# A change to a kernel

A Trainium2 kernel in raw Bass. Each change is traced through the code before it is run; then its result is given, and at the end why.

## The inputs

From the reference program:

~~~python
kernel_name = 'mk_macaron_d1_jaxref_r8_1b28fb'
~~~

The reference program's inputs, by name, type and shape:

~~~text
L0_attn_x: float32 [4, 512, 128]
L0_attn_in_proj_w: float32 [772, 128]
L0_attn_conv_w: float32 [512, 4]
L0_attn_conv_b: float32 [512]
L0_attn_dt_bias: float32 [4]
L0_attn_A_log: float32 [4]
L0_attn_D: float32 [4]
L0_attn_norm_w: float32 [256]
L0_attn_out_proj_w: float32 [128, 256]
L0_attn_ln_w: float32 [128]
L0_attn_ln_b: float32 [128]
L0_ffn_Wr: float32 [128, 8]
L0_ffn_br: float32 [8]
L0_ffn_W1: float32 [8, 128, 512]
L0_ffn_b1: float32 [8, 512]
L0_ffn_W2: float32 [8, 512, 128]
L0_ffn_b2: float32 [8, 128]
~~~

## The kernel

This version passes the check below. Parts that the changes do not touch are left out, as marked.

~~~python
import concourse.bass as bass
from concourse import mybir
from contextlib import ExitStack
F32 = mybir.dt.float32
BF16 = mybir.dt.bfloat16
I32 = mybir.dt.int32
U32 = mybir.dt.uint32
ALU = mybir.AluOpType
ACT = mybir.ActivationFunctionType
AX = mybir.AxisListType
ds = bass.ds
P = 128
BATCH, SEQ, D = 4, 512, 128
TOK = BATCH * SEQ
NT = TOK // P
NC = SEQ // P
NE, HID, KTOP = 8, 512, 2
HC = HID // P
NG = KTOP * NT
SLOT_TILES = NG + NE - 1
TRIO = 3
LAP = 2 * TRIO
TURNS = SLOT_TILES // LAP
assert LAP > SLOT_TILES - TURNS * LAP > 0
W1W = HID + HC
INNER, STATE, HEADS, HD, TAPS = 256, 128, 4, 64, 4
CONV = INNER + 2 * STATE
IC = INNER // P
VECS = NE * HC + CONV // P + IC
EPS = 1e-5
LEAST_DECAY = -100.0
RSQRT_SEED = float(0x5F3759DF)
Z0, DT0, X0 = 0, INNER, INNER + HEADS
WCOLS = 2 * INNER + 2 * STATE + HEADS
class Steps:
    def __init__(self, engine, sem):
        self.engine, self.sem, self.base, self.n, self.fixed = engine, sem, 0, 0, 0
    def done(self, instruction):
        instruction.then_inc(self.sem, 1)
        self.n += 1
    def settle(self):
        self.engine.wait_ge(self.sem, self.base + self.n)
    def link(self, instruction):
        self.done(instruction)
        self.settle()
    def enter(self, i, per):
        self.fixed = self.base + self.n
        self.base, self.n, self.per = self.fixed + i * per, 0, per
    def leave(self, count):
        assert self.n == self.per, (self.n, self.per)
        self.base, self.n = self.fixed + count * self.per, 0
BLOCKS = (2, 3, 0, 1, 4, 5)
def early(turn, u):
    return isinstance(turn, int) and turn * LAP + u < TRIO
def beyond(i, n):
    return not (isinstance(i, int) and i < n)
def in_steps(engine, ahead):
    def step(turn, u):
        for k in sorted(ahead, reverse=True):
            t, w = turn + (u + k) // LAP, (u + k) % LAP
            if not (isinstance(t, int) and t * LAP + w >= SLOT_TILES):
                ahead[k](t, w)
    for early_step in range(-max(ahead), 0):
        for k in sorted(ahead, reverse=True):
            if early_step + k >= 0:
                ahead[k](0, early_step + k)
# ... lines 67 to 73 left out
def tiles_of(u):
    return len(range(u, SLOT_TILES, LAP))
def row(tensor, t):
    return tensor[:, ds(t, 1), :].rearrange("p a c -> p (a c)")
def macaron_block(nc, x, in_proj_w, conv_w, conv_b, dt_bias, A_log, D_skip, norm_w, out_proj_w,
                  ln_w, ln_b, Wr, br, W1, b1, W2, b2, out):
    ctx = ExitStack()
    with ctx:
        def sb(name, shape, dt=F32):
            return ctx.enter_context(nc.sbuf_tensor(name, shape, dt))
        def sem(name):
            return ctx.enter_context(nc.semaphore(name))
        X = sb("X", [P, NT, D])
        XN = sb("XN", [P, NT, D])
        XNT = sb("XNT", [P, TOK])
# ... lines 89 to 96 left out
        WT = sb("WT", [P, WCOLS])
        out_rows = sb("out_rows", [P, INNER])
        WoT = sb("WoT", [P, IC, D])
        cw = sb("cw", [P, TAPS, TAPS])
# ... lines 101 to 108 left out
        lnb = sb("lnb", [P, D])
        ident = sb("ident", [P, P])
        ones = sb("ones", [P, P])
        upto = sb("upto", [P, P])
        after = sb("after", [P, P])
        before_bf = sb("before_bf", [P, P], BF16)
# ... lines 115 to 167 left out
        XG = [sb(f"XG{u}", [P, D]) for u in range(LAP)]
        XT = [sb(f"XT{u}", [P, P]) for u in range(TRIO)]
        W1B = [sb(f"W1B{u}", [P, W1W]) for u in range(TRIO)]
        H = [sb(f"H{u}", [P, HC, P]) for u in range(TRIO)]
        YS = [sb(f"YS{u}", [P, D]) for u in range(LAP)]
# ... lines 173 to 175 left out
        sp = [sb(f"sp{k}", [P, NT, HEADS]) for k in range(5)]
        dt = sb("dt", [P, NT, HEADS])
        la = sb("la", [P, NT, HEADS])
        decay = sb("decay", [P, 3, NT, HEADS])
        dtd = sb("dtd", [P, NT, HEADS])
        acc = [sb(f"acc{k}", [P, SEQ]) for k in range(TAPS)]
        conv = [sb(f"conv{k}", [P, SEQ]) for k in range(TAPS)]
        gz = Y12
        xdt = [sb(f"xdt{u}", [P, INNER]) for u in range(2)]
        xend = [sb(f"xend{u}", [P, INNER]) for u in range(2)]
        btok = [sb(f"btok{u}", [P, STATE]) for u in range(2)]
        gm = [sb(f"gm{u}", [P, P]) for u in range(2)]
        seg_rhs = [sb(f"seg_rhs{u}", [P, HEADS, P]) for u in range(2)]
        eseg = [sb(f"eseg{u}", [P, HEADS, P]) for u in range(2)]
        mix = [sb(f"mix{u}", [P, HEADS, P]) for u in range(2)]
        spare = sb("spare", [P, 1])
        S = sb("S", [P, INNER])
        S_kept = sb("S_kept", [P, INNER])
        yi = sb("yi", [P, INNER])
        yt = [sb(f"yt{u}", [P, INNER]) for u in range(2)]
        y2T = sb("y2T", [P, NC, IC, P])
        sq = [sb(f"sq{u}", [P, IC, P]) for u in range(2)]
        O = sb("O", [P, NT, D + 1])
        res, fin = Y1, Y2
        PS = [ctx.enter_context(nc.psum_tensor(f"PS{i}", [P, 512], F32)) for i in range(8)]
        xn_dram = nc.dram_tensor("xn_rows", [TOK, D], F32, kind="Internal").ap()
        y_dram = nc.dram_tensor("y_rows", [KTOP * TOK + SLOT_TILES * P, D], F32, kind="Internal").ap()
# ... lines 203 to 261 left out
        s_es = sem("s_es")
        s_xd = sem("s_xd")
        s_xe = sem("s_xe")
        s_gmm = sem("s_gmm")
        s_mix = sem("s_mix")
        s_yp = sem("s_yp")
        s_u = sem("s_u")
        s_S = sem("s_S")
        s_kept = sem("s_kept")
        s_yt = sem("s_yt")
        s_yT = sem("s_yT")
        s_y2 = sem("s_y2")
        s_sq = sem("s_sq")
        s_sqs = sem("s_sqs")
# ... lines 276 to 281 left out
        N_CONST = 10
        QUARTER = NG // 4
        EARLIER = NT - NC
        N_PARAMS = 12 + 2 * IC
        WR, PARAMS, WEIGHTS = 16 * 2, 16 * N_PARAMS, 16 * 3
        def wait_xn(engine, n, g):
            if g == 1:
                engine.wait_ge(s_xn[1], NC * (n + 1))
            else:
                engine.wait_ge(s_xn[0], NC * ((BATCH - 1) * n + max(g, 1)))
        @block.sync
        def _(sp_):
            for g in range(BATCH):
                sp_.dma_start(X[:, g * NC:(g + 1) * NC, :], xf[:, g * NC:(g + 1) * NC, :]).then_inc(s_x[g], 16)
            sp_.dma_start(WrS[:], Wr).then_inc(s_wr, 16)
            sp_.dma_start(BrS[:], br.partition_broadcast(P)).then_inc(s_wr, 16)
            params = [
                (vec_rows[0:NE * HC, :], b1.rearrange("e (c p) -> (e c) p", p=P)),
                (in_rows[:, 0:2, :], in_proj_w[0:INNER, :].rearrange("(c p) d -> p c d", p=P)),
                (in_rows[:, 2:6, :], in_proj_w[INNER:INNER + CONV, :].rearrange("(c p) d -> p c d", p=P)),
                (in_rows_dt[:], in_proj_w[INNER + CONV:INNER + CONV + HEADS, :]),
                (out_rows[:], out_proj_w),
                (cw[:], conv_w.rearrange("(c p) k -> p c k", p=P)),
                (vec_rows[NE * HC:NE * HC + TAPS, :], conv_b.rearrange("(c p) -> c p", p=P)),
                (vec_rows[NE * HC + TAPS:VECS, :], norm_w.rearrange("(c p) -> c p", p=P)),
                (dtb[:], dt_bias.partition_broadcast(P)), (alog[:], A_log.partition_broadcast(P)),
                (lnw[:], ln_w.partition_broadcast(P)), (lnb[:], ln_b.partition_broadcast(P)),
            ]
            params += [(Dch[k * HD:(k + 1) * HD, c:c + 1], D_skip[2 * c + k:2 * c + k + 1].partition_broadcast(HD))
                       for c in range(IC) for k in range(2)]
            assert len(params) == N_PARAMS
            for dst, src in params:
                sp_.dma_start(dst, src).then_inc(s_par, 16)
            for dst, src in (
                (W1S[:, :, 0:HID], W1.rearrange("e d h -> d e h")),
                (W2S[:].rearrange("p e c d -> p (e c) d"), W2.rearrange("e (c p) d -> p (e c) d", p=P)),
                (B2S[:], b2.partition_broadcast(P)),
            ):
                sp_.dma_start(dst, src).then_inc(s_w, 16)
            xn_v = xn_dram.rearrange("(t p) d -> p t d", p=P)
            y_v = y_dram[0:KTOP * TOK, :].rearrange("(k t p) d -> k p t d", p=P, k=KTOP)
            for layer in range(2):
                for g in range(BATCH):
                    wait_xn(sp_, 2 * layer, g)
                    sp_.dma_start(xn_v[:, g * NC:(g + 1) * NC, :], XN[:, g * NC:(g + 1) * NC, :]).then_inc(s_xnd, 16)
                for u in range(LAP):
                    sp_.wait_ge(s_sc[u], 16 * tiles_of(u) * (layer + 1))
                for g in (0, BATCH - 1, *range(1, BATCH - 1)):
                    for k, Y in enumerate((Y1, Y2)):
                        sp_.dma_start(Y[:, g * NC:(g + 1) * NC, :], y_v[k, :, g * NC:(g + 1) * NC, :]).then_inc(s_yl[g], 16)
            for g in range(BATCH):
                if g < BATCH - 1:
                    sp_.wait_ge(s_comb, 2 + g + 1)
                else:
                    sp_.wait_ge(s_comb_pool, 2)
                sp_.dma_start(of[:, g * NC:(g + 1) * NC, :], X[:, g * NC:(g + 1) * NC, :]).then_inc(s_out, 16)
            sp_.wait_ge(s_out, 16 * BATCH)
        def heads(ap):
            return ap.rearrange("p (h d) -> p h d", h=HEADS)
        def by_chunk(k, q):
            return (decay[:, k, ds(q, 1), :].rearrange("p a h -> p (a h)").unsqueeze(2)
                    .broadcast_to([P, HEADS, HD]))
        @block.gpsimd
        def _(pool):
            g = nc.gpsimd
            st = Steps(pool, s_pool)
            st.done(g.memset(ident[:], 0.0))
            st.done(g.memset(ones[:], 1.0))
            st.done(g.memset(upto[:], 1.0))
            st.done(g.memset(after[:], 1.0))
            st.done(g.memset(before_bf[:], 1.0))
            st.done(g.memset(ones_bf[:], 1.0))
            st.settle()
            g.affine_select(out=ident[:], in_=ident[:], compare_op=ALU.not_equal, fill=1.0, base=0,
                            pattern=[[-1, P]], channel_multiplier=1).then_inc(s_const, 1)
            g.affine_select(out=upto[:], in_=upto[:], compare_op=ALU.is_ge, fill=0.0, base=0,
                            pattern=[[1, P]], channel_multiplier=-1).then_inc(s_const, 1)
            g.affine_select(out=after[:], in_=after[:], compare_op=ALU.is_gt, fill=0.0, base=0,
                            pattern=[[-1, P]], channel_multiplier=1).then_inc(s_const, 1)
            g.affine_select(out=before_bf[:], in_=before_bf[:], compare_op=ALU.is_gt, fill=0.0, base=0,
                            pattern=[[1, P]], channel_multiplier=-1).then_inc(s_const, 1)
            small = dict(allow_small_or_imprecise_dtypes=True)
            g.iota(iota_e[:], pattern=[[1, NE]], base=0, channel_multiplier=0, **small).then_inc(s_const, 1)
            g.iota(iota_t[:], pattern=[[P, NT]], base=0, channel_multiplier=0, **small).then_inc(s_const, 1)
            g.iota(iota_st[:], pattern=[[1, SLOT_TILES]], base=0, channel_multiplier=0, **small).then_inc(s_const, 1)
            g.iota(iota_p[:], pattern=[[0, 1]], base=0, channel_multiplier=1, **small).then_inc(s_const, 1)
            g.iota(slot_id[:], pattern=[[P, SLOT_TILES]], base=0, channel_multiplier=1, **small).then_inc(s_const, 1)
            g.iota(group_val[:], pattern=[[1, NG]], base=-NG, channel_multiplier=0, **small).then_inc(s_const, 1)
            g.iota(iota_a[:], pattern=[[1, SLOT_TILES], [0, NG]], base=0, channel_multiplier=0, **small).then_inc(s_iota, 1)
            g.iota(iota_b[:], pattern=[[1, P], [0, NG]], base=0, channel_multiplier=0, **small).then_inc(s_iota, 1)
            def experts(layer):
                pool.wait_ge(s_xnd, 16 * BATCH * (layer + 1))
                pool.wait_ge(s_rows, layer + 1)
                def gather(j):
                    u = j % LAP
                    if j >= LAP:
                        pool.wait_ge(s_xt, layer * SLOT_TILES + j - LAP + 1)
                    g.indirect_dma_start(out=XG[u][:], out_offset=None, in_=xn_dram,
                                         in_offset=bass.IndirectOffsetOnAxis(ap=rows_in[:, j:j + 1], axis=0)
                                         ).then_inc(s_gath[u], 16)
                def scatter(j):
                    u = j % LAP
                    pool.wait_ge(s_yc, layer * SLOT_TILES + j + 1)
                    g.indirect_dma_start(out=y_dram, in_=YS[u][:], in_offset=None,
                                         out_offset=bass.IndirectOffsetOnAxis(ap=rows_out[:, j:j + 1], axis=0)
                                         ).then_inc(s_sc[u], 16)
# ... lines 388 to 399 left out
            def mixer():
                def segments(q, u):
                    if beyond(q, 2):
                        pool.wait_ge(s_seg, q - 1)
                    g.tensor_tensor(seg_rhs[u][:], upto[:].unsqueeze(1).broadcast_to([P, HEADS, P]),
                                    row(la, q).unsqueeze(2).broadcast_to([P, HEADS, P]), ALU.mult).then_inc(s_segr, 1)
                def mixing(q, u):
                    pool.wait_ge(s_gmm, q + 1)
                    pool.wait_ge(s_es, q + 1)
                    if beyond(q, 2):
                        pool.wait_ge(s_yp, q - 1)
                    g.tensor_tensor(mix[u][:], eseg[u][:], gm[u][:].unsqueeze(1).broadcast_to([P, HEADS, P]),
                                    ALU.mult).then_inc(s_mix, 1)
                def squares(q, u):
                    pool.wait_ge(s_sq, q + 1)
                    g.tensor_tensor(sq[u][:, 0, :], sq[u][:, 0, :], sq[u][:, 1, :], ALU.add).then_inc(s_sqs, 1)
# ... lines 416 to 424 left out
                def batch(b, last_batch=False):
                    for c in range(NC):
                        q = b * NC + c
                        u = c % 2
                        if not (last_batch and c >= NC - 2):
                            segments(q + 2, u)
                        if beyond(q, 3):
                            squares(q - 3, 1 - u)
                        mixing(q, u)
                        if 0 < c < NC - 1:
                            pool.wait_ge(s_S, b * (NC - 1) + c)
                            g.tensor_tensor(heads(S_kept[:]), heads(S[:]), by_chunk(2, q), ALU.mult).then_inc(s_kept, 1)
                batch(0)
                with pool.Fori(1, BATCH - 1) as b:
                    batch(b)
                batch(BATCH - 1, True)
                for q in range(NT - 3, NT):
                    squares(q, q % 2)
            experts(0)
            mixer()
            experts(1)
        @block.tensor
        def _(pe):
            mm = nc.tensor.matmul
            def keep_busy(n):
                for _ in range(n):
                    mm(PS[0][:, 0:P], ident[:], ones[:], start=True, stop=True)
            def norm_project(n, rhs, width, besides=None):
                def small(g):
                    bank = PS[1 if g == BATCH - 1 and not besides else 2]
                    pe.wait_ge(s_xnt, BATCH * n + g + 1)
                    for t in range(g * NC, (g + 1) * NC):
                        last = mm(bank[:, t * width:(t + 1) * width], XNT[:, t * P:(t + 1) * P], rhs,
                                  start=True, stop=True)
                    if g == BATCH - 1 or (g == BATCH - 2 and not besides):
                        last.then_inc(s_small, 1)
                if n:
                    pe.wait_ge(s_near, n)
                    keep_busy(26 if n == 1 else 20)
                for groups in ((0, 1), (2, 3)) if besides else ((0, 1), (2,), (3,)):
                    for k in groups:
                        wait_xn(pe, n, k)
                        for c in range(NC):
                            last = nc.tensor.transpose(PS[3 + k][:, c * P:(c + 1) * P], XN[:, k * NC + c, :], ident[:])
                        last.then_inc(s_lnT, 1)
                    if besides and 0 in groups:
# ... lines 471 to 475 left out
            def weights():
                pe.wait_ge(s_par, PARAMS)
                for c in range(4):
                    nc.tensor.transpose(PS[6][:, c * P:(c + 1) * P], in_rows[:, c, :], ident[:])
                for c in range(2):
                    nc.tensor.transpose(PS[7][:, c * P:(c + 1) * P], in_rows[:, 4 + c, :], ident[:])
                nc.tensor.transpose(PS[7][:, 256:256 + HEADS], in_rows_dt[:], ident[0:HEADS, 0:HEADS])
                nc.tensor.transpose(PS[7][:, 260:260 + VECS], vec_rows[:], ident[0:VECS, 0:VECS])
                for c in range(IC):
                    last = nc.tensor.transpose(PS[5][:, c * P:(c + 1) * P], out_rows[:, c * P:(c + 1) * P], ident[:])
                last.then_inc(s_prep, 1)
            def experts(layer):
                pe.wait_ge(s_picks, layer + 1)
                mm(PS[3][:, 0:NT * NE], before_bf[:], picks_bf[:], start=True, stop=True)
                mm(PS[4][:, 0:NT * NE], ones_bf[:], picks_bf[:], start=True, stop=True).then_inc(s_cnt, 1)
                pe.wait_ge(s_w1s, 1)
                pe.wait_ge(s_ids, 2 * (layer + 1))
                for q in range(NG):
                    if q % QUARTER == 0:
                        pe.wait_ge(s_ob, 4 * layer + q // QUARTER + 1)
                    last = mm(PS[5][:, 0:2 * SLOT_TILES], onehot_b[:, :, q], rhs_ids[:, :, :, q],
                              start=(q == 0), stop=(q == NG - 1))
                last.then_inc(s_idp, 1)
# ... lines 499 to 501 left out
                def turned(turn, u):
                    j = turn * LAP + u
                    pe.wait_ge(s_gath[u], 16 * (layer * tiles_of(u) + turn + 1))
                    if not (early(turn, u) and u == 0):
                        pe.wait_ge(s_xtc, B0 + j)
                    nc.tensor.transpose(PS[0][:, 0:P], XG[u][:], ident[:]).then_inc(s_xt, 1)
                def up(turn, u):
                    j = turn * LAP + u
                    w = u % TRIO
                    pe.wait_ge(s_xtc, B0 + j + 1)
                    pe.wait_ge(s_w1, B0 + j + 1)
                    for half, ready in enumerate((s_upa, s_upb)):
                        for c in range(2):
                            h = 2 * half + c
                            last = mm(PS[2 + TRIO * half + w][:, c * P:(c + 1) * P], W1B[w][:, h * P:(h + 1) * P],
                                      XT[w][:], start=True, stop=True)
                        last.then_inc(ready, 1)
                def down(turn, u):
                    j = turn * LAP + u
                    w = u % TRIO
                    e = pe.value_load(te_i[0:1, ds(j, 1)], min_val=0, max_val=NE - 1)
                    pe.wait_ge(s_ra, B0 + j + 1)
                    pe.wait_ge(s_rb, B0 + j + 1)
                    if not (early(turn, u) and u == 0):
                        pe.wait_ge(s_yc, B0 + j)
                    for c in range(HC):
                        last = mm(PS[1][:, 0:D], H[w][:, c, :], W2S[:, ds(e, 1), c, :].rearrange("p a d -> p (a d)"),
                                  start=(c == 0), stop=(c == HC - 1))
                    last.then_inc(s_y, 1)
                in_steps(pe, {2: turned, 1: up, 0: down})
            def mixer():
                def project(n, m):
                    k = BLOCKS[m]
                    if m == 0 and not beyond(n, 1):
                        pe.wait_ge(s_xnt, BATCH + 1)
                    if m >= 2:
                        pe.wait_ge(s_cv, n * TAPS + (m - 1))
                    elif beyond(n, 1):
                        pe.wait_ge(s_silu, n * 6 - 1 + m)
                    w0 = X0 + k * P if k < TAPS else Z0 + (k - TAPS) * P
                    mm(PS[m % 2][:], WT[:, w0:w0 + P], XNT[:, ds(n * SEQ, SEQ)], start=True,
                       stop=True).then_inc(s_proj, 1)
                def segments(q, u):
                    pe.wait_ge(s_segr, q + 1)
                    if beyond(q, 1):
                        pe.wait_ge(s_es, q)
                    mm(PS[5][:], after[:], seg_rhs[u][:].rearrange("p h t -> p (h t)"), start=True,
                       stop=True).then_inc(s_seg, 1)
                def batch(b, last_batch=False):
                    first = isinstance(b, int) and b == 0
                    def s1(c):
                        q = b * NC + c
                        tile = slice(c * P, (c + 1) * P)
                        if c == 0:
                            pe.wait_ge(s_silu, b * 6 + TAPS)
                        if c:
                            pe.wait_ge(s_xe, b * (NC - 1) + c)
                        elif not first:
                            pe.wait_ge(s_xd, q)
                        for i in range(IC):
                            nc.tensor.transpose(PS[2][:, i * P:(i + 1) * P], conv[i][:, tile], ident[:])
                        mm(PS[2][:, 2 * P:3 * P], conv[2][:, tile], conv[3][:, tile], start=True,
                           stop=True).then_inc(s_tr, 1)
                        if c < NC - 1:
                            if not (first and c == 0):
                                pe.wait_ge(s_bt, b * (NC - 1) + c)
                            if not first and c == 0:
                                pe.wait_ge(s_oc, q - 2)
                            if not first and c == 2:
                                pe.wait_ge(s_oc, q - 3)
                            nc.tensor.transpose(PS[4][:, 2 * P:3 * P], conv[2][:, tile], ident[:]).then_inc(s_trb, 1)
                    def s2(c):
                        q = b * NC + c
                        tile = slice(c * P, (c + 1) * P)
                        u = c % 2
                        if not (first and c == 0):
                            pe.wait_ge(s_yt, q)
                        for i in range(IC):
                            mm(PS[6][:, i * P:(i + 1) * P], conv[i][:, tile], diagD[:, i, :], start=(i == 0),
                               stop=False, skip_group_check=True)
                        pe.wait_ge(s_mix, q + 1)
                        pe.wait_ge(s_xd, q + 1)
                        for h in range(HEADS):
                            last = mm(PS[6][:, h * HD:(h + 1) * HD], mix[u][:, h, :], xdt[u][:, h * HD:(h + 1) * HD],
                                      start=False, stop=True, skip_group_check=True)
                        if c:
                            pe.wait_ge(s_S, b * (NC - 1) + c)
                            last = mm(PS[6][:, INNER:2 * INNER], conv[3][:, tile], S[:], start=True, stop=True,
                                      skip_group_check=True)
                        last.then_inc(s_yp, 1)
                        if c < NC - 1:
                            pe.wait_ge(s_bt, b * (NC - 1) + c + 1)
                            pe.wait_ge(s_xe, b * (NC - 1) + c + 1)
                            if not (first and c == 0):
                                pe.wait_ge(s_S, b * (NC - 1) + c)
                            mm(PS[3][:, 0:INNER], btok[u][:], xend[u][:], start=True, stop=True).then_inc(s_u, 1)
                    def s3(c):
                        q = b * NC + c
                        pe.wait_ge(s_yt, q + 1)
                        if not (first and c == 0):
                            pe.wait_ge(s_y2, q)
                        for i in range(IC):
                            last = nc.tensor.transpose(PS[7][:, i * P:(i + 1) * P], yt[c % 2][:, i * P:(i + 1) * P], ident[:])
                        last.then_inc(s_yT, 1)
                    if first:
                        pe.wait_ge(s_la, 1)
                        flat = la[:].rearrange("p t h -> p (t h)")
                        for k, m in enumerate((upto, after, ones)):
                            last = mm(PS[3][:, k * NT * HEADS:(k + 1) * NT * HEADS], m[:], flat, start=True, stop=True)
                        last.then_inc(s_dec, 1)
                    s1(0)
                    if first:
                        segments(0, 0)
                    if not last_batch:
                        project(b + 1, 0)
                    if first:
                        segments(1, 1)
                        pe.wait_ge(s_dece, 1)
                    for c in range(NC):
                        if c + 1 < NC:
                            s1(c + 1)
                        if c == NC - 1 and not last_batch:
                            segments(b * NC + c + 2, c % 2)
                        s2(c)
                        if not last_batch:
                            project(b + 1, c + 1)
                        if c < (NC - 2 if last_batch else NC - 1):
                            segments(b * NC + c + 2, c % 2)
                        if c:
                            s3(c - 1)
                        if not (first and c < 2):
                            pe.wait_ge(s_bt, b * (NC - 1) + min(c + 2, NC - 1))
                            project_out(b * NC + c - 2, (c - 2) % NC)
                    if not last_batch:
                        project(b + 1, TAPS + 1)
                    s3(NC - 1)
                def project_out(q, c):
                    pe.wait_ge(s_y2, q + 1)
                    if beyond(q, 1):
                        pe.wait_ge(s_oc, q)
                    for i in range(IC):
                        mm(PS[4][:, 0:D], y2T[:, c, i, :], WoT[:, i, :], start=(i == 0), stop=(i == IC - 1))
                    pe.wait_ge(s_sqs, q + 1)
                    mm(PS[4][:, D:D + 1], sq[c % 2][:, 0, :], ones[:, 0:1], start=True, stop=True).then_inc(s_o, 1)
                norm_project(1, WT[:, DT0:DT0 + HEADS], HEADS, lambda m: project(0, m))
                for m in range(2, TAPS + 2):
                    project(0, m)
                batch(0)
                with pe.Fori(1, BATCH - 1) as b:
                    batch(b)
                batch(BATCH - 1, True)
                project_out(NT - 2, NC - 2)
                project_out(NT - 1, NC - 1)
# ... lines 655 to 664 left out
        def _(act):
            A = nc.scalar.activation
            st = Steps(act, s_act)
            def norm(n, g):
                act.wait_ge(s_rs, n + 1)
                if n == 1:
                    act.wait_ge(s_xnd, 16 * BATCH)
                for t in range(g * NC, (g + 1) * NC):
                    A(XN[:, t, :], X[:, t, :], ACT.Identity, bias=shift[:, t:t + 1],
                      scale=rs[:, t:t + 1]).then_inc(s_xn[1], 1)
            def norm_project(n, besides=None):
                norm(n, 1)
                for g in range(BATCH):
                    act.wait_ge(s_lnT, BATCH * n + g + 1)
                    A(XNT[:, g * SEQ:(g + 1) * SEQ], PS[3 + g][:], ACT.Copy).then_inc(s_xnt, 1)
                    if g == 1 and besides:
                        besides(0)
                        besides(1)
            def weights():
                act.wait_ge(s_prep, 1)
                act.wait_ge(s_par, PARAMS)
                st.done(A(WT[:, Z0:Z0 + INNER], PS[6][:, 0:INNER], ACT.Copy))
                st.done(A(WT[:, X0:X0 + INNER], PS[6][:, INNER:2 * INNER], ACT.Copy))
                st.done(A(WT[:, X0 + INNER:X0 + CONV], PS[7][:, 0:2 * P], ACT.Copy))
                st.done(A(WT[:, DT0:DT0 + HEADS], PS[7][:, 256:256 + HEADS], ACT.Copy))
                st.done(A(W1S[:, :, HID:W1W], PS[7][:, 260:260 + NE * HC].rearrange("p (e c) -> p e c", e=NE), ACT.Copy))
# ... lines 691 to 704 left out
                def weights_of(turn, u):
                    j = turn * LAP + u
                    w = u % TRIO
                    e = act.value_load(te_i[0:1, ds(j, 1)], min_val=0, max_val=NE - 1)
                    if not early(turn, u):
                        act.wait_ge(s_upb, B0 + j - TRIO + 1)
                        act.wait_ge(s_ra, B0 + j - TRIO + 1)
                        act.wait_ge(s_rb, B0 + j - TRIO + 1)
                    A(W1B[w][:], W1S[:, ds(e, 1), :].rearrange("p a h -> p (a h)"), ACT.Copy).then_inc(s_w1, 1)
                def relu(turn, u):
                    j = turn * LAP + u
                    w = u % TRIO
                    act.wait_ge(s_upb, B0 + j + 1)
                    act.wait_ge(s_w1, B0 + j + 1)
                    if not early(turn, u):
                        act.wait_ge(s_y, B0 + j - TRIO + 1)
                    for c in range(2):
                        last = A(H[w][:, 2 + c, :], PS[2 + TRIO + w][:, c * P:(c + 1) * P], ACT.Relu,
                                 bias=W1B[w][:, HID + 2 + c:HID + 3 + c])
                    last.then_inc(s_rb, 1)
# ... lines 725 to 732 left out
            def mixer():
                def tap(n, m):
                    k = BLOCKS[m]
                    act.wait_ge(s_proj, n * 6 + (m + 1))
                    if beyond(n, 1):
                        act.wait_ge(s_silu, n * 6 - 6 + (m + 1))
                    A(acc[m][:], PS[m % 2][:], ACT.Identity, bias=cb[:, k:k + 1],
                      scale=cw[:, k, TAPS - 1:TAPS]).then_inc(s_tap, 1)
                def silu(n, m):
                    if m < TAPS:
                        act.wait_ge(s_cv, n * TAPS + (m + 1))
                        if beyond(n, 1):
                            act.wait_ge(s_yp, n * NC)
                        A(conv[BLOCKS[m]][:], acc[m][:], ACT.Silu).then_inc(s_silu, 1)
                    else:
                        act.wait_ge(s_proj, n * 6 + (m + 1))
                        A(gz[:, m - TAPS, ds(n * NC, NC), :].rearrange("p c t -> p (c t)"), PS[m % 2][:], ACT.Silu).then_inc(s_silu, 1)
                def decays(q, u):
                    act.wait_ge(s_seg, q + 1)
                    if beyond(q, 2):
                        act.wait_ge(s_mix, q - 1)
                    A(eseg[u][:].rearrange("p h t -> p (h t)"), PS[5][:], ACT.Exp).then_inc(s_es, 1)
                def copy_out(q):
                    act.wait_ge(s_o, q + 1)
                    A(row(O, q), PS[4][:, 0:D + 1], ACT.Copy).then_inc(s_oc, 1)
                def load_table(function):
                    A(spare[:], ones[:, 0:1], function).then_inc(s_table, 1)
                def batch(b, last_batch=False):
                    first = isinstance(b, int) and b == 0
                    def copy_b(c):
                        act.wait_ge(s_trb, b * (NC - 1) + (c + 1))
                        if c >= 2:
                            act.wait_ge(s_u, b * (NC - 1) + (c - 1))
                        elif not first:
                            act.wait_ge(s_u, b * (NC - 1))
                        A(btok[c % 2][:], PS[4][:, 2 * P:3 * P], ACT.Copy).then_inc(s_bt, 1)
                    def squares(c):
                        q = b * NC + c
                        act.wait_ge(s_y2, q + 1)
                        if not (first and c < 2):
                            act.wait_ge(s_o, q - 1)
                        A(sq[c % 2][:], y2T[:, c, :, :], ACT.Square).then_inc(s_sq, 1)
                    copy_b(0)
                    if first:
                        act.wait_ge(s_dec, 1)
                        A(decay[:].rearrange("p k t h -> p (k t h)"), PS[3][:, 0:3 * NT * HEADS],
# ... lines 779 to 781 left out
                    for c in range(NC):
                        if c + 1 < NC - 1:
                            copy_b(c + 1)
                        if not last_batch:
                            tap(b + 1, c)
                            if c == 0 and not first:
                                load_table(ACT.Exp)
                        if not (last_batch and c >= NC - 2):
# ... lines 790 to 795 left out
                        if c and c < NC - 1:
                            squares(c - 1)
                        if not (first and c < 2):
                            copy_out(b * NC + c - 2)
                    if not last_batch:
# ... lines 801 to 814 left out
                with act.Fori(1, BATCH - 1) as b:
                    batch(b)
                batch(BATCH - 1, True)
                copy_out(NT - 2)
                copy_out(NT - 1)
# ... lines 820 to 826 left out
        def _(dve):
# ... lines 828 to 832 left out
                def link(instruction):
                    nonlocal k
                    st.done(instruction)
                    if besides:
                        besides(k)
                        k += 1
                    st.settle()
# ... lines 840 to 844 left out
            def in_turn(action, tiles):
                return lambda k: action(tiles[k]) if k < len(tiles) else None
            def statistics(src, t):
                side.done(v.bn_stats(stats[:, t, :], src[:, t, :]))
            def scales(lo, hi, besides=None):
                side.settle()
                for t in range(lo, hi):
                    st.done(v.bn_aggr(mv[:, t, :], stats[:, t, :]))
                st.settle()
                st.link(v.tensor_scalar(rv[:, lo:hi], mv[:, lo:hi, 1], EPS, None, ALU.add))
                rsqrt(rs[:, lo:hi], rv[:, lo:hi], rt[:, lo:hi], besides)
            def norm(n, head, prepare):
                def apply(t):
                    v.tensor_scalar(XN[:, t, :], X[:, t, :], mv[:, t, 0:1], rs[:, t:t + 1],
                                    ALU.subtract, ALU.mult).then_inc(s_xn[0], 1)
# ... lines 860 to 869 left out
            def parameters():
                dve.wait_ge(s_par, PARAMS)
                dve.wait_ge(s_w1s, 1)
                for c in range(IC):
                    st.done(v.tensor_scalar(diagD[:, c, :], ident[:], Dch[:, c:c + 1], None, ALU.mult))
                st.settle()
            def route(layer):
# ... lines 877 to 924 left out
                def by_group(ap, n):
                    return ap[:].unsqueeze(1).broadcast_to([P, n, NG])
# ... lines 927 to 953 left out
                def copy_xt(turn, u):
                    j = turn * LAP + u
                    w = u % TRIO
                    dve.wait_ge(s_xt, B0 + j + 1)
                    if not early(turn, u):
                        dve.wait_ge(s_upb, B0 + j - TRIO + 1)
                    v.tensor_copy(XT[w][:], PS[0][:, 0:P]).then_inc(s_xtc, 1)
                def relu(turn, u):
                    j = turn * LAP + u
                    w = u % TRIO
                    dve.wait_ge(s_upa, B0 + j + 1)
                    dve.wait_ge(s_w1, B0 + j + 1)
                    for c in range(2):
                        last = v.tensor_scalar(H[w][:, c, :], PS[2 + w][:, c * P:(c + 1) * P],
                                               W1B[w][:, HID + c:HID + c + 1], 0.0, ALU.add, ALU.max)
                    last.then_inc(s_ra, 1)
                def add_bias(turn, u):
                    j = turn * LAP + u
                    e = dve.value_load(te_i[0:1, ds(j, 1)], min_val=0, max_val=NE - 1)
                    dve.wait_ge(s_y, B0 + j + 1)
                    if beyond(turn, 1):
                        dve.wait_ge(s_sc[u], 16 * (layer * tiles_of(u) + turn))
                    v.tensor_tensor(YS[u][:], PS[1][:, 0:D], row(B2S, e), ALU.add).then_inc(s_yc, 1)
                in_steps(dve, {2: copy_xt, 1: relu, 0: add_bias})
            def combine(layer, g):
                first_choice(layer, g)
                side.settle()
                for t in range(g * NC, (g + 1) * NC):
                    last = add_choice(1, Y2, t)
                last.then_inc(s_comb, 1)
            def add_choice(k, Y, t):
                return v.scalar_tensor_tensor(out=X[:, t, :], in0=Y[:, t, :], scalar=gate[:, k, t:t + 1],
                                              in1=X[:, t, :], op0=ALU.mult, op1=ALU.add)
            def first_choice(layer, g):
                dve.wait_ge(s_yl[g], 32 * (layer + 1))
                for t in range(g * NC, (g + 1) * NC):
                    side.done(add_choice(0, Y1, t))
            def time_steps(besides):
                def link(instruction):
                    st.done(instruction)
                    besides()
                    st.settle()
# ... lines 996 to 1010 left out
                st.link(v.tensor_scalar(z, dtr[:], 0.0, None, ALU.max))
                st.link(v.scalar_tensor_tensor(out=dt[:], in0=p, scalar=2.0, in1=z, op0=ALU.mult, op1=ALU.add))
                dve.wait_ge(s_w1s, 1)
                st.link(v.tensor_tensor(la[:], dt[:], expA[:].unsqueeze(1).broadcast_to([P, NT, HEADS]), ALU.mult))
                v.tensor_scalar(la[:], la[:], -1.0, LEAST_DECAY, ALU.mult, ALU.max).then_inc(s_la, 1)
                dve.wait_ge(s_dece, 1)
                st.link(v.tensor_tensor(dtd[:], dt[:], decay[:, 1, :, :], ALU.mult))
            def rms(lo, hi, besides=None):
                dve.wait_ge(s_oc, hi)
                st.link(v.tensor_scalar(rv[:, lo:hi], O[:, lo:hi, D], 1.0 / INNER, EPS, ALU.mult, ALU.add))
                rsqrt(rs[:, lo:hi], rv[:, lo:hi], rt[:, lo:hi], besides)
            def residual(lo, hi):
                for t in range(lo, hi):
                    side.done(v.scalar_tensor_tensor(out=res[:, t, :], in0=O[:, t, 0:D], scalar=rs[:, t:t + 1],
                                                     in1=XN[:, t, :], op0=ALU.mult, op1=ALU.add))
            def weigh(t):
                side.done(v.scalar_tensor_tensor(out=fin[:, t, :], in0=res[:, t, :], scalar=mv[:, t, 0:1], in1=lnw[:],
                                                 op0=ALU.subtract, op1=ALU.mult))
            def add_normed(t):
                side.done(v.scalar_tensor_tensor(out=X[:, t, :], in0=fin[:, t, :], scalar=rs[:, t:t + 1], in1=X[:, t, :],
                                                 op0=ALU.mult, op1=ALU.add))
            def finish_earlier(c):
                if c == 0:
                    rms(0, EARLIER - NC)
                elif c == 1:
                    residual(0, EARLIER - NC)
                elif c == 2:
                    rms(EARLIER - NC, EARLIER)
                    residual(EARLIER - NC, EARLIER)
                else:
                    side.settle()
                    for t in range(EARLIER):
                        statistics(res, t)
            def finish():
# ... lines 1045 to 1051 left out
                    add_normed(t)
                residual(EARLIER, NT)
                side.settle()
                for t in range(NT):
                    statistics(res if t >= EARLIER else X, t)
                side.settle()
                dve.sem_inc(s_near, 1)
                for t in range(NT):
                    st.done(v.bn_aggr(mv[:, t, :], stats[:, t, :]))
                st.settle()
                st.link(v.tensor_scalar(rv[:], mv[:, :, 1], EPS, None, ALU.add))
                rsqrt(rs[:], rv[:], rt[:], in_turn(weigh, range(EARLIER, NT)))
            def finish_last():
                side.settle()
                for t in range(EARLIER, NT):
                    add_normed(t)
                side.settle()
                for t in range(EARLIER, NT):
                    statistics(X, t)
            def mixer():
                def by_head(tensor, q):
                    return row(tensor, q).unsqueeze(2).broadcast_to([P, HEADS, HD])
                def tap(n, m, j):
                    back = TAPS - 1 - j
                    if j == 0:
                        dve.wait_ge(s_tap, n * TAPS + (m + 1))
                    else:
                        side.settle()
                    last = v.scalar_tensor_tensor(out=acc[m][:, back:SEQ], in0=PS[m % 2][:, 0:SEQ - back],
                                                  scalar=cw[:, BLOCKS[m], j:j + 1], in1=acc[m][:, back:SEQ],
                                                  op0=ALU.mult, op1=ALU.add)
                    if j < TAPS - 2:
                        side.done(last)
                    else:
                        last.then_inc(s_cv, 1)
                def taps(n, m):
                    for j in range(TAPS - 1):
                        tap(n, m, j)
                def batch(b, last_batch=False):
                    first = isinstance(b, int) and b == 0
                    def d1(c):
                        q = b * NC + c
                        u = c % 2
                        dve.wait_ge(s_tr, q + 1)
                        if not (first and c < 2):
                            dve.wait_ge(s_mix, q - 1)
                        v.tensor_tensor(gm[u][:], PS[2][:, INNER:INNER + P], upto[:], ALU.mult).then_inc(s_gmm, 1)
                        if not (first and c < 2):
                            dve.wait_ge(s_yp, q - 1)
                        v.tensor_tensor(heads(xdt[u][:]), heads(PS[2][:, 0:INNER]), by_head(dt, q),
                                        ALU.mult).then_inc(s_xd, 1)
                        if c < NC - 1:
                            if c >= 2:
                                dve.wait_ge(s_u, b * (NC - 1) + (c - 1))
                            elif not first:
                                dve.wait_ge(s_u, b * (NC - 1))
                            v.tensor_tensor(heads(xend[u][:]), heads(PS[2][:, 0:INNER]), by_head(dtd, q),
                                            ALU.mult).then_inc(s_xe, 1)
                    def d2(c, between):
                        q = b * NC + c
                        u = c % 2
                        between(0)
                        dve.wait_ge(s_yp, q + 1)
                        if c:
                            st.done(v.tensor_tensor(heads(yi[:]), heads(PS[6][:, INNER:2 * INNER]), by_chunk(0, q),
                                                    ALU.mult))
                        between(1)
                        if c < NC - 1:
                            dve.wait_ge(s_u, b * (NC - 1) + (c + 1))
                            if c:
                                dve.wait_ge(s_kept, b * (NC - 2) + c)
                                v.tensor_tensor(S[:], S_kept[:], PS[3][:, 0:INNER], ALU.add).then_inc(s_S, 1)
                            else:
                                v.tensor_copy(S[:], PS[3][:, 0:INNER]).then_inc(s_S, 1)
                        if not (first and c < 2):
                            dve.wait_ge(s_yT, q - 1)
                        if c:
                            st.settle()
                            v.tensor_tensor(yt[u][:], yi[:], PS[6][:, 0:INNER], ALU.add).then_inc(s_yt, 1)
                        else:
                            v.tensor_copy(yt[u][:], PS[6][:, 0:INNER]).then_inc(s_yt, 1)
                        between(2)
                    def d3(c):
                        q = b * NC + c
                        dve.wait_ge(s_yT, q + 1)
                        if c == 0:
                            dve.wait_ge(s_silu, (b + 1) * 6)
                        if not first:
                            dve.wait_ge(s_o, q - NC + 1)
                        v.tensor_tensor(y2T[:, c, :, :], PS[7][:, 0:INNER].rearrange("p (i t) -> p i t", i=IC),
                                        gz[:, :, ds(q, 1), :].rearrange("p i a t -> p i (a t)"), ALU.mult).then_inc(s_y2, 1)
                    d1(0)
                    for c in range(NC):
                        if c + 1 < NC:
                            d1(c + 1)
                        if c == NC - 1 and not last_batch:
                            taps(b + 1, c)
                        d2(c, (lambda k: None) if last_batch or c == NC - 1 else (lambda k: tap(b + 1, c, k)))
                        if c and c < NC - 1:
                            d3(c - 1)
                        if last_batch:
                            finish_earlier(c)
                    d3(NC - 2)
                    d3(NC - 1)
                for m in range(2):
                    taps(0, m)
                rest = [(m, j) for m in (2, 3) for j in range(TAPS - 1)]
                time_steps(lambda: tap(0, *rest.pop(0)) if rest else None)
                assert not rest
                before, before_side = st.n, side.n
                batch(0)
                steps, side_steps = st.n - before, side.n - before_side
                with dve.Fori(1, BATCH - 1) as b:
                    st.enter(b - 1, steps)
                    side.enter(b - 1, side_steps)
                    batch(b)
                    st.leave(BATCH - 2)
                    side.leave(BATCH - 2)
                batch(BATCH - 1, True)
            def on_arrival(t):
                if t % NC == 0:
                    dve.wait_ge(s_x[t // NC], 16)
                statistics(X, t)
            def first_choice_of_2(k):
                if k == 0:
                    dve.wait_ge(s_yl[2], 32)
                if k < NC:
                    side.done(add_choice(0, Y1, 2 * NC + k))
            def second_half_of_x():
                side.settle()
                for t in range(2 * NC, 3 * NC):
                    st.done(add_choice(1, Y2, t))
                st.settle()
                dve.wait_ge(s_comb_pool, 1)
                for t in range(2 * NC, NT):
                    statistics(X, t)
# ... lines 1188 to 1211 left out
_INS = ["L0_attn_x", "L0_attn_in_proj_w", "L0_attn_conv_w", "L0_attn_conv_b", "L0_attn_dt_bias", "L0_attn_A_log",
        "L0_attn_D", "L0_attn_norm_w", "L0_attn_out_proj_w", "L0_attn_ln_w", "L0_attn_ln_b", "L0_ffn_Wr", "L0_ffn_br",
        "L0_ffn_W1", "L0_ffn_b1", "L0_ffn_W2", "L0_ffn_b2"]
def kernel(**inputs):
# ... lines 1216 to 1221 left out
    for name in _INS:
        a = _np.ascontiguousarray(inputs[name])
        arrays[f"in_{name}"] = a
        args.append(nc.dram_tensor(f"in_{name}", a.shape, _mybir.dt.from_np(a.dtype), kind="ExternalInput").ap())
    out = nc.dram_tensor("out_x", (BATCH, SEQ, D), F32, kind="ExternalOutput").ap()
# ... lines 1227 to 1230 left out
~~~

## The check

Each version is built for the chip and then run in the instruction-level simulator with its race detector on. The run must end, and the outputs must be finite and agree with the reference within bounds. A version can fail by a data race, a semaphore race, a deadlock, NaN or inf, wrong values, a read of memory that it has not written, or a refusal by the build. The simulator fills memory that was never written with NaN and refuses most reads of bytes that still belong to an earlier tile.

## Change 1, to the kernel above

~~~diff
--- before.py
+++ after.py
@@ -336,6 +336,8 @@
                     sp_.wait_ge(s_comb_pool, 2)
                 sp_.dma_start(of[:, g * NC:(g + 1) * NC, :], X[:, g * NC:(g + 1) * NC, :]).then_inc(s_out, 16)
             sp_.wait_ge(s_out, 16 * BATCH)
+        x_by_token = (PS[2][:, 0:INNER], PS[3][:, INNER:2 * INNER])
+        CB = (PS[2][:, INNER:INNER + P], PS[7][:, INNER:INNER + P])
         def heads(ap):
             return ap.rearrange("p (h d) -> p h d", h=HEADS)
         def by_chunk(k, q):
@@ -554,13 +556,16 @@
                         tile = slice(c * P, (c + 1) * P)
                         if c == 0:
                             pe.wait_ge(s_silu, b * 6 + TAPS)
-                        if c:
-                            pe.wait_ge(s_xe, b * (NC - 1) + c)
+                        if c >= 2:
+                            pe.wait_ge(s_xe, b * (NC - 1) + (c - 1))
                         elif not first:
-                            pe.wait_ge(s_xd, q)
+                            if c:
+                                pe.wait_ge(s_xd, q - 1)
+                            else:
+                                pe.wait_ge(s_xe, b * (NC - 1))
                         for i in range(IC):
-                            nc.tensor.transpose(PS[2][:, i * P:(i + 1) * P], conv[i][:, tile], ident[:])
-                        mm(PS[2][:, 2 * P:3 * P], conv[2][:, tile], conv[3][:, tile], start=True,
+                            nc.tensor.transpose(x_by_token[c % 2][:, i * P:(i + 1) * P], conv[i][:, tile], ident[:])
+                        mm(CB[c % 2], conv[2][:, tile], conv[3][:, tile], start=True,
                            stop=True).then_inc(s_tr, 1)
                         if c < NC - 1:
                             if not (first and c == 0):
@@ -1095,17 +1100,17 @@
                         dve.wait_ge(s_tr, q + 1)
                         if not (first and c < 2):
                             dve.wait_ge(s_mix, q - 1)
-                        v.tensor_tensor(gm[u][:], PS[2][:, INNER:INNER + P], upto[:], ALU.mult).then_inc(s_gmm, 1)
+                        v.tensor_tensor(gm[u][:], CB[u], upto[:], ALU.mult).then_inc(s_gmm, 1)
                         if not (first and c < 2):
                             dve.wait_ge(s_yp, q - 1)
-                        v.tensor_tensor(heads(xdt[u][:]), heads(PS[2][:, 0:INNER]), by_head(dt, q),
+                        v.tensor_tensor(heads(xdt[u][:]), heads(x_by_token[u]), by_head(dt, q),
                                         ALU.mult).then_inc(s_xd, 1)
                         if c < NC - 1:
                             if c >= 2:
                                 dve.wait_ge(s_u, b * (NC - 1) + (c - 1))
                             elif not first:
                                 dve.wait_ge(s_u, b * (NC - 1))
-                            v.tensor_tensor(heads(xend[u][:]), heads(PS[2][:, 0:INNER]), by_head(dtd, q),
+                            v.tensor_tensor(heads(xend[u][:]), heads(x_by_token[u]), by_head(dtd, q),
                                             ALU.mult).then_inc(s_xe, 1)
                     def d2(c, between):
                         q = b * NC + c
~~~

### Trace

**Step 1. Hunks, in order.**
- Hunk 1 adds two tuples. `x_by_token` is PS[2] columns 0:256 for even chunks and PS[3] columns 256:512 for odd chunks. `CB` is PS[2] columns 256:384 and PS[7] columns 256:384.
- Hunk 2 changes `s1(c)` on the tensor engine. The waits at its head become: `c >= 2` waits `s_xe` at b*3 + c-1; c=1 (not first) waits `s_xd` at q-1; c=0 (not first) waits `s_xe` at 3b. Transposes and the C·B matmul go to the parity's columns.
- Hunk 3 changes `d1(c)` on the vector engine, where `gm`, `xdt` and `xend` read the parity's columns. Increments of `s_gmm`, `s_xd`, `s_xe` stay.

**Step 2. Sizes and operands.** INNER is 256 and P is 128. PS tensors are [128, 512] fp32, one 2 KiB bank each. Columns 256:512 of PS[3] and 256:384 of PS[7] are in bounds. The vector reads have one PSUM input each (`upto`, `dt` and `dtd` are in SBUF), so the one-PSUM-input rule holds. `heads` of a 256-column slice gives [128, 4, 64] as before. No SBUF is added.

**Step 3. Are the new bytes written before they are read?** `d1(c)` waits `s_tr` at q+1. `s1(c)` gives that increment on the C·B matmul, after the two transposes. Matmuls complete in program order, and u equals c % 2 on both sides, so both operands are present. Closed by `dve.wait_ge(s_tr, q + 1)`.

**Step 4. Is the same parity's data overwritten too early?** Take b=1.
- s1(0), q=4: waits `s_xe` 3, which is d1(2) of batch 0, the last even reader. Its `gm` and `xdt` reads precede `xend` on the vector queue.
- s1(1), q=5: waits `s_xd` 4, d1(3) of batch 0. Chunk 3 has no `xend`, so that is its last read.
- s1(2), q=6: waits `s_xe` 4, d1(0) of this batch.
- s1(3), q=7: waits `s_xe` 5, d1(1).
In batch 0, s1(0) and s1(1) have no earlier same-parity reader, s1(2) waits 1 and s1(3) waits 2. The last batch is b=3, with waits 9, 12, 10 and 11. Byte for byte the double buffer is sound.

**Step 5. Are accumulation bits harmed?** The new writes in PS[3] and PS[7] share banks with the state matmul (`PS[3][:, 0:INNER]`, start and stop both true) and the transposes of `s3`. Neither accumulates over several matmuls. Clearing has_written bits over the bank therefore loses nothing, and data stays. The four-step group in PS[6] is in another bank. Closed.

**Step 6. The decay matmuls in batch 0.** They fill PS[3] columns 0:192, and the scalar engine reads them with `A(decay[:]..., PS[3][:, 0:3 * NT * HEADS]`. The first write to PS[3] columns 256:512 is in s1(1), after `pe.wait_ge(s_dece, 1)`. The increment of `s_dece` lies in left-out lines. By its use before `dtd` it follows the exponentials. No fault is claimed there.

**Step 7. Can the tensor engine write bank 7 while the vector engine reads it?** The readers of PS[7] columns 0:256 are the `d3` instructions, each ending in `s_y2`. Tensor order in batch b around chunk 1: s1(2), s2(1), project(b+1, 2), segments, s3(0), then project_out(4b-1) when not first. Then loop c=2 begins with s1(3), which writes `CB[1]` in PS[7].

Vector order: d1(2), d2(1), d3(0), d1(3), d2(2), d3(1). d3(0) waits `s_yT` 4b+1, given by s3(0), and ends by raising `s_y2` to 4b+1.

Which waits precede the matmul of s1(3)?
- s3(0) waits `s_yt` 4b+1, given by d2(0), and `s_y2` 4b, which is the previous batch.
- project_out(4b-1) waits `s_y2` 4b, again before d3(0).
- project(b+1, 2) waits `s_cv` 4(b+1)+1, given within d2(0).
- s1(3) itself waits `s_xe` 3b+2, given by d1(1), earlier than d3(0).
None of these reaches d3(0). With b=0, project_out is skipped, and still nothing waits `s_y2` 1 until s3(1), which comes after s1(3) and s2(2). So once s3(0) has fired `s_yT`, d3(0) may read bank 7 on all 128 partitions while the C·B matmul writes bank 7. The columns differ, but the Trainium skill's PSUM page says a different address in the same bank and quadrant still collides, and that the hardware does not arbitrate.

**Step 8. Bank 3, first pairing: the state product against the read of x.** s2(0) writes `mm(PS[3][:, 0:INNER], btok[u][:], xend[u][:]...`. Before it the tensor engine waits `s_mix` q+1, `s_xd` q+1, `s_bt` and `s_xe` 3b+1. All of these concern chunk 0. d1(1) runs before d2(0) on the vector engine and reads `x_by_token[1]` in PS[3] for `xdt` and `xend`. Its release is `s_tr` from s1(1), issued just before s2(0). No wait asks for `s_xd` q+2 or `s_xe` 3b+2. The pair is unordered too. Likewise s2(2) writes bank 3 with waits on `s_xe` 3b+3, given by d1(2), while d1(3) may be reading odd x there. Before the change those reads were in PS[2].

**Step 9. Bank 3, second pairing: x transposes against the state read.** d2(1) reads `PS[3][:, 0:INNER]` in `v.tensor_tensor(S[:], S_kept[:], PS[3][:, 0:INNER], ALU.add)`, released by `s_u` of s2(1) and ending in `s_S` 3b+2. s1(3) transposes into PS[3] columns 256:512, and the next wait for `s_S` 3b+2 is in s2(2), later. Unordered again.

**Step 10. Might disjoint columns of a bank be acceptable here?** The untouched code has waits that serve only bank separation. In PS[4], columns 256:384 hold B and 0:129 hold the output. The tensor engine still waits `s_bt` before `project_out`, and s1(2) waits `s_oc` at q-3 before transposing B. Those columns never overlap, so these waits matter only for the bank. For PS[7] and PS[3] no such wait was added. The check names a race detector. A detector going by bytes alone would let this through, which is the remaining doubt.

**Step 11. Deadlock or count faults?** Every new wait value is reached by earlier vector work: `s_xe` 3b and `s_xd` 4b come from the previous batch, `s_xe` 3b+1 and 3b+2 from d1(0) and d1(1). The tensor work that these depend on is issued earlier. Each is met monotonically by one increment stream. No hang and no semaphore race follow.

**Step 12. Weighing.** Data values, initialisation, legality and progress all close. At least three kinds of unordered same-bank access remain. The earliest is in batch 0: s2(0) writing PS[3] beside d1(1) reading it. The s1(3) writes to PS[3] beside d2(1), and to PS[7] beside d3(0), follow. The forecast is a PSUM bank conflict reported as a data race.

Verdict before the run: it fails with a data race (chance of passing: 12 in 100).

### Result

The version failed with a data race.

~~~text
PsumBankConflict: PSUM bank conflict (core 0): DVE READ(PS3) and the earlier PE WRITE(PS3) both use PSUM bank 3, partitions 0-31, and nothing orders them: the earlier instruction is PE instruction #538 and engine DVE is only synchronized with PE instructions through #530.
Prior Instruction I-1982 :  PE Matmult wait:S[s_xe]>=1 out=[dt.float32@PS3_set:[[512, 128], [1, 256]]] in=[dt.float32@xend0_set:[[256, 128], [1, 256]], dt.float32@btok0_set:[[128, 128], [1, 128]]] start_tensor_calc=True stop_tensor_calc=True tile_size=(128, 128) tile_position=(0, 0)  update:S[s_u]++1
Current Instruction I-5401 : DVE TensorTensor out=[dt.float32@xdt1_set:[[256, 128], [1, 256]]] in=[dt.float32@PS3_set+256:[[512, 128], [1, 256]], dt.float32@dt_set+4:[[64, 128], [1, 4], [0, 64]]] op=AluOpType.mult  update:S[s_xd]++1
~~~

## Why change 1 failed

Another version passed the same check. Against the failing version:

~~~diff
--- before.py
+++ after.py
@@ -336,8 +336,6 @@
                     sp_.wait_ge(s_comb_pool, 2)
                 sp_.dma_start(of[:, g * NC:(g + 1) * NC, :], X[:, g * NC:(g + 1) * NC, :]).then_inc(s_out, 16)
             sp_.wait_ge(s_out, 16 * BATCH)
-        x_by_token = (PS[2][:, 0:INNER], PS[3][:, INNER:2 * INNER])
-        CB = (PS[2][:, INNER:INNER + P], PS[7][:, INNER:INNER + P])
         def heads(ap):
             return ap.rearrange("p (h d) -> p h d", h=HEADS)
         def by_chunk(k, q):
@@ -563,9 +561,10 @@
                                 pe.wait_ge(s_xd, q - 1)
                             else:
                                 pe.wait_ge(s_xe, b * (NC - 1))
+                        bank = PS[2 + c % 2]
                         for i in range(IC):
-                            nc.tensor.transpose(x_by_token[c % 2][:, i * P:(i + 1) * P], conv[i][:, tile], ident[:])
-                        mm(CB[c % 2], conv[2][:, tile], conv[3][:, tile], start=True,
+                            nc.tensor.transpose(bank[:, i * P:(i + 1) * P], conv[i][:, tile], ident[:])
+                        mm(bank[:, INNER:INNER + P], conv[2][:, tile], conv[3][:, tile], start=True,
                            stop=True).then_inc(s_tr, 1)
                         if c < NC - 1:
                             if not (first and c == 0):
@@ -599,12 +598,18 @@
                             pe.wait_ge(s_xe, b * (NC - 1) + c + 1)
                             if not (first and c == 0):
                                 pe.wait_ge(s_S, b * (NC - 1) + c)
-                            mm(PS[3][:, 0:INNER], btok[u][:], xend[u][:], start=True, stop=True).then_inc(s_u, 1)
+                            if c >= 2:
+                                pe.wait_ge(s_y2, q - 1)
+                            elif c == 0 and not first:
+                                pe.wait_ge(s_y2, q)
+                            mm(PS[7][:, INNER:2 * INNER], btok[u][:], xend[u][:], start=True, stop=True).then_inc(s_u, 1)
                     def s3(c):
                         q = b * NC + c
                         pe.wait_ge(s_yt, q + 1)
                         if not (first and c == 0):
                             pe.wait_ge(s_y2, q)
+                        if c + 1 < NC - 1:
+                            pe.wait_ge(s_S, b * (NC - 1) + (c + 2))
                         for i in range(IC):
                             last = nc.tensor.transpose(PS[7][:, i * P:(i + 1) * P], yt[c % 2][:, i * P:(i + 1) * P], ident[:])
                         last.then_inc(s_yT, 1)
@@ -1100,17 +1105,17 @@
                         dve.wait_ge(s_tr, q + 1)
                         if not (first and c < 2):
                             dve.wait_ge(s_mix, q - 1)
-                        v.tensor_tensor(gm[u][:], CB[u], upto[:], ALU.mult).then_inc(s_gmm, 1)
+                        v.tensor_tensor(gm[u][:], PS[2 + u][:, INNER:INNER + P], upto[:], ALU.mult).then_inc(s_gmm, 1)
                         if not (first and c < 2):
                             dve.wait_ge(s_yp, q - 1)
-                        v.tensor_tensor(heads(xdt[u][:]), heads(x_by_token[u]), by_head(dt, q),
+                        v.tensor_tensor(heads(xdt[u][:]), heads(PS[2 + u][:, 0:INNER]), by_head(dt, q),
                                         ALU.mult).then_inc(s_xd, 1)
                         if c < NC - 1:
                             if c >= 2:
                                 dve.wait_ge(s_u, b * (NC - 1) + (c - 1))
                             elif not first:
                                 dve.wait_ge(s_u, b * (NC - 1))
-                            v.tensor_tensor(heads(xend[u][:]), heads(x_by_token[u]), by_head(dtd, q),
+                            v.tensor_tensor(heads(xend[u][:]), heads(PS[2 + u][:, 0:INNER]), by_head(dtd, q),
                                             ALU.mult).then_inc(s_xe, 1)
                     def d2(c, between):
                         q = b * NC + c
@@ -1125,9 +1130,9 @@
                             dve.wait_ge(s_u, b * (NC - 1) + (c + 1))
                             if c:
                                 dve.wait_ge(s_kept, b * (NC - 2) + c)
-                                v.tensor_tensor(S[:], S_kept[:], PS[3][:, 0:INNER], ALU.add).then_inc(s_S, 1)
+                                v.tensor_tensor(S[:], S_kept[:], PS[7][:, INNER:2 * INNER], ALU.add).then_inc(s_S, 1)
                             else:
-                                v.tensor_copy(S[:], PS[3][:, 0:INNER]).then_inc(s_S, 1)
+                                v.tensor_copy(S[:], PS[7][:, INNER:2 * INNER]).then_inc(s_S, 1)
                         if not (first and c < 2):
                             dve.wait_ge(s_yT, q - 1)
                         if c:
~~~

The message names two accesses to PSUM bank 3. The PE write is `mm(PS[3][:, 0:INNER], btok[u][:], xend[u][:]...` in `s2(0)` of batch 0, waiting `s_xe>=1` and reading xend0. The DVE read is the `xdt1` multiply of `d1(1)`, through `x_by_token[1]`, `PS[3][:, INNER:2 * INNER]`.

`d1(1)` is released by `s_tr` from `s1(1)`. The PE then runs `s2(0)`, whose waits cover only `d1(0)` (`s_xd` 1, `s_xe` 1). DVE is thus synchronized through PE #530 and meets #538 unordered. The columns differ. The deciding rule, in the message and on the skill's PSUM page, is that two engines may not be unordered on one bank and quadrant.

In the earlier passing kernel the x reads were in bank 2 and `s1` waited for them, while in the chunk loop bank 3 held only the product, released by `s_S`.

The repair gives x and CB a bank per parity, `PS[2 + c % 2]`, and moves the product to `PS[7][:, INNER:2 * INNER]`. New `s_y2` waits before the product and an `s_S` wait before the `s3` transposes order bank 7. That cures the conflict.

A chip would be harmed where they overlap: the page reports `PSUM_COLLISION`, status 1004, and wrong data for colliding readers, disjoint columns included.

The trace in hindsight. Step 8 decided it; its first pairing is the pair in the message. No step that the forecast rests on is false. Step 5 miscounts the group in PS[6]: the code issues six matmuls there (two with `diagD`, four by head), not four, and its conclusion stands. The result settles the doubt in step 10: the checker goes by bank, not by bytes. Two other pairings of the trace were not run to a report: `s1(3)` against `d2(1)` in bank 3 (step 9), and `s1(3)` against `d3(0)` in bank 7 (step 7). The passing version has neither. Its `s1` writes no bank 7, and its bank 3 no longer holds the product. Step 6 rested on left-out lines for the `s_dece` increment, and claimed no fault there.

To carry over. When a PSUM double buffer is placed in spare columns of banks already in use, check for each bank and quadrant that every PE write is ordered with every vector or scalar access there, and every vector access with every scalar one, whatever the columns, since waits that guard the bytes do not guard the bank.
